# A change to a kernel

A Trainium2 kernel in Tile for eight cores. Each change is traced through the code before it is run; then its result is given, and at the end why.

## The reference

~~~python
import numpy as np
import jax
import jax.numpy as jnp
def _softmax(x, axis=-1):
    return jax.nn.softmax(x, axis=axis)
def _gelu(x):
    return jax.nn.gelu(x, approximate=True)
def _silu(x):
    return jax.nn.silu(x)
def _sigmoid(x):
    return jax.nn.sigmoid(x)
def _layernorm(x, axis=-1, eps=1e-5):
    m = jnp.mean(x, axis=axis, keepdims=True)
    v = jnp.var(x, axis=axis, keepdims=True)
    return (x - m) / jnp.sqrt(v + eps)
def _scatter_add(tgt, idx, src, axis=0):
    return tgt.at[idx].add(src)
def _segment_sum(src, seg, n):
    return jax.ops.segment_sum(src, seg, n)
kernel_name = 'mk_conv_preact_d1_conv_nhwc768_8fdda3'
def setup_float32(seed: int = 0):
    np.random.seed(seed)
    _w = jnp.asarray
    def _rec_inputs():
        import jax
        import jax.numpy as jnp
        _gk = jax.random.key(0)
        x = 7.572e-06 + 1 * jax.random.normal(jax.random.fold_in(_gk, 1), (64, 14, 14, 768), jnp.float32)
        return x
    x = _rec_inputs()
    def _L0_conv_setup():
        import jax, jax.numpy as jnp
        import numpy as np
        B, H, W = (64, 14, 14)
        DIM, NH, LORA = (768, 12, 4)
        HD = DIM // NH
        key = jax.random.key(0)
        ks = jax.random.split(key, 12)
        s = 0.02
        return {'x': jax.random.normal(ks[0], (B, H, W, DIM), dtype=jnp.float32), 'qkv_w': jax.random.normal(ks[1], (3 * DIM, DIM), dtype=jnp.float32) * s, 'qkv_b': jax.random.normal(ks[2], (3 * DIM,), dtype=jnp.float32) * s, 'proj_w': jax.random.normal(ks[3], (DIM, DIM), dtype=jnp.float32) * s, 'proj_b': jax.random.normal(ks[4], (DIM,), dtype=jnp.float32) * s, 'la_q': jax.random.normal(ks[5], (LORA, DIM), dtype=jnp.float32) * s, 'lb_q': jax.random.normal(ks[6], (DIM, LORA), dtype=jnp.float32) * s, 'la_v': jax.random.normal(ks[7], (LORA, DIM), dtype=jnp.float32) * s, 'lb_v': jax.random.normal(ks[8], (DIM, LORA), dtype=jnp.float32) * s, 'rel_pos_h': jax.random.normal(ks[9], (2 * H - 1, HD), dtype=jnp.float32) * s, 'rel_pos_w': jax.random.normal(ks[10], (2 * W - 1, HD), dtype=jnp.float32) * s}
    _L0_conv_all = _L0_conv_setup()
    _L0_conv_in = {k: v for k, v in _L0_conv_all.items() if k in ('qkv_w', 'qkv_b', 'proj_w', 'proj_b', 'la_q', 'lb_q', 'la_v', 'lb_v', 'rel_pos_h', 'rel_pos_w', )}
    del _L0_conv_all
    return {
        "x": x,
        "L0_conv_qkv_w": _L0_conv_in["qkv_w"],
        "L0_conv_qkv_b": _L0_conv_in["qkv_b"],
        "L0_conv_proj_w": _L0_conv_in["proj_w"],
        "L0_conv_proj_b": _L0_conv_in["proj_b"],
        "L0_conv_la_q": _L0_conv_in["la_q"],
        "L0_conv_lb_q": _L0_conv_in["lb_q"],
        "L0_conv_la_v": _L0_conv_in["la_v"],
        "L0_conv_lb_v": _L0_conv_in["lb_v"],
        "L0_conv_rel_pos_h": _L0_conv_in["rel_pos_h"],
        "L0_conv_rel_pos_w": _L0_conv_in["rel_pos_w"],
    }
def reference_float32(x, L0_conv_qkv_w, L0_conv_qkv_b, L0_conv_proj_w, L0_conv_proj_b, L0_conv_la_q, L0_conv_lb_q, L0_conv_la_v, L0_conv_lb_v, L0_conv_rel_pos_h, L0_conv_rel_pos_w):
    import jax
    import jax.numpy as jnp
    def _L0_conv_ref(x, qkv_w, qkv_b, proj_w, proj_b, la_q, lb_q, la_v, lb_v, rel_pos_h, rel_pos_w):
        import jax, jax.numpy as jnp
        import numpy as np
        B, H, W = (64, 14, 14)
        DIM, NH, LORA = (768, 12, 4)
        HD = DIM // NH
        b, h, w, c = x.shape
        nh, hd = (NH, c // NH)
        scale = hd ** (-0.5)
        qkv = x @ qkv_w.T + qkv_b
        new_q = x @ la_q.T @ lb_q.T
        new_v = x @ la_v.T @ lb_v.T
        qkv = qkv.at[..., :c].add(new_q)
        qkv = qkv.at[..., 2 * c:].add(new_v)
        qkv = qkv.reshape(b, h * w, 3, nh, hd).transpose(2, 0, 3, 1, 4)
        qkv = qkv.reshape(3, b * nh, h * w, hd)
        q, k, v = (qkv[0], qkv[1], qkv[2])
        attn = jnp.einsum('bqd,bkd->bqk', q * scale, k)
        idx_h = jnp.arange(h)[:, None] - jnp.arange(h)[None, :] + (h - 1)
        idx_w = jnp.arange(w)[:, None] - jnp.arange(w)[None, :] + (w - 1)
        Rh = rel_pos_h[idx_h]
        Rw = rel_pos_w[idx_w]
        r_q = q.reshape(b * nh, h, w, hd)
        rel_h = jnp.einsum('bhwc,hkc->bhwk', r_q, Rh)
        rel_w = jnp.einsum('bhwc,wkc->bhwk', r_q, Rw)
        attn = (attn.reshape(b * nh, h, w, h, w) + rel_h[:, :, :, :, None] + rel_w[:, :, :, None, :]).reshape(b * nh, h * w, h * w)
        attn = jax.nn.softmax(attn, axis=-1)
        out = jnp.einsum('bqk,bkd->bqd', attn, v)
        out = out.reshape(b, nh, h, w, hd).transpose(0, 2, 3, 1, 4).reshape(b, h, w, c)
        return out @ proj_w.T + proj_b
    def _gn(v, G=32, eps=1e-5):
        B_, H_, W_, C_ = v.shape
        g = v.reshape(B_, H_, W_, G, C_ // G)
        m = jnp.mean(g, axis=(1, 2, 4), keepdims=True)
        s = jnp.var(g, axis=(1, 2, 4), keepdims=True)
        return ((g - m) / jnp.sqrt(s + eps)).reshape(v.shape)
    def _ln_c(v, eps=1e-6):
        m = jnp.mean(v, axis=-1, keepdims=True)
        s = jnp.var(v, axis=-1, keepdims=True)
        return (v - m) / jnp.sqrt(s + eps)
    def _ln_t(v, eps=1e-5):
        m = jnp.mean(v, axis=-1, keepdims=True)
        s = jnp.var(v, axis=-1, keepdims=True)
        return (v - m) / jnp.sqrt(s + eps)
    def _to_tokens(v):
        B_, H_, W_, C_ = v.shape
        return v.reshape(B_, H_ * W_, C_)
    def _from_tokens(t, like):
        return t.reshape(like.shape)
    x = x + _L0_conv_ref(_gn(x), L0_conv_qkv_w, L0_conv_qkv_b, L0_conv_proj_w, L0_conv_proj_b, L0_conv_la_q, L0_conv_lb_q, L0_conv_la_v, L0_conv_lb_v, L0_conv_rel_pos_h, L0_conv_rel_pos_w)
    return x
_drawn_inputs = setup_float32
def setup_float32(seed=0):
    import zlib
    import numpy as np
    out = dict(_drawn_inputs(seed))
    spreads = {}
    factors = {'L0_conv_qkv_b': 5.121,
     'L0_conv_proj_b': 2.778,
     'L0_conv_la_q': 8.0,
     'L0_conv_lb_q': 8.0,
     'L0_conv_la_v': 8.0,
     'L0_conv_lb_v': 8.0,
     'L0_conv_rel_pos_h': 8.0,
     'L0_conv_rel_pos_w': 8.0}
    for name, (base, spread) in spreads.items():
        noise = np.random.default_rng([zlib.crc32(name.encode()), seed]).standard_normal(out[name].shape)
        drawn = base * np.exp(spread * noise) if base else spread * noise
        out[name] = jnp.asarray(drawn.astype(out[name].dtype))
    for name, factor in factors.items():
        out[name] = (out[name] * factor).astype(out[name].dtype)
    return out
def setup_inputs():
    return {k: jnp.asarray(v).astype(jnp.bfloat16) for k, v in setup_float32(0).items()}
def reference(**inputs):
    out = reference_float32(**{k: v.astype(jnp.float32) for k, v in inputs.items()})
    return jax.tree.map(lambda v: v.astype(jnp.bfloat16), out)
~~~

## The kernel

This version passes the check below.

~~~python
import ml_dtypes
import numpy as np
import concourse.bass as bass
import concourse.tile as tile
from concourse import mybir
from concourse.replica_groups import get_cc_xor_peer_info
BF = mybir.dt.bfloat16
F32 = mybir.dt.float32
ALU = mybir.AluOpType
ACTF = mybir.ActivationFunctionType
P = 128
D = 768
NC = 6
NH = 12
HD = 64
T = 196
NI = 8
NT = NI * T
NJ = 13
N_CORES = 8
EPS = 1e-5
RC_LO, RC_HI = 2.0 ** -64, 2.0 ** 100
def input_shard_spec():
    return {}
START = [j * P for j in range(11)] + [NT - T, NT - T + P, NT]
NLAND = 9
PIECES = [(j, 0, D) for j in range(9)] + [(j, h * D // 2, (h + 1) * D // 2) for j in range(9, 13) for h in range(2)]
V_START = list(range(T, NT, P)) + [NT]
V_UNITS = (4, 4, 4, 3, 3, 4, 0)
G = 96
NV = 3
def rows_of(j):
    return START[j + 1] - START[j]
def kernel(tc, ins, outs):
    nc = tc.nc
    x = ins["x"]
    out = outs[0]
    xf = x[:, :, :, :].rearrange("b h w c -> (b h w) c")
    of = out[:, :, :, :].rearrange("b h w c -> (b h w) c")
    ident_np = np.eye(P, dtype=np.float32)
    gm = np.zeros((P, NC, 32), np.float32)
    gt = np.zeros((32, NC, P), np.float32)
    for c in range(NC):
        for p in range(P):
            g = (c * P + p) // 24
            gm[p, c, g] = 1.0 / 48.0
            gt[g, c, p] = 1.0
    oh = np.zeros((P, T), np.float32)
    for k in range(T):
        for lo in (14, 64):
            oh[lo + k // 14, k] = 1.0
            oh[lo + 32 + k % 14, k] = 1.0
    rev = np.zeros((P, 27), np.float32)
    for r in range(27):
        rev[r, 26 - r] = 1.0
    bf = ml_dtypes.bfloat16
    d_cst = nc.inline_tensor(np.concatenate([ident_np, rev, oh], 1).astype(bf), name="c_cst")
    d_gm = nc.inline_tensor(gm.reshape(P, NC * 32), name="c_gm")
    d_gt = nc.inline_tensor(gt.reshape(32, NC * P).astype(bf), name="c_gt")
    land = nc.dram_tensor("land", [N_CORES - 1, START[NLAND], D], BF)
    with (
        tc.tile_pool(name="const", bufs=1) as const,
        tc.tile_pool(name="big", bufs=1) as big,
        tc.tile_pool(name="work", bufs=2) as work,
        tc.tile_pool(name="ps_mm", bufs=6, space=bass.MemoryType.PSUM) as ps_mm,
        tc.tile_pool(name="ps_po", bufs=2, space=bass.MemoryType.PSUM) as ps_po,
    ):
        def mm(name="mm"):
            return ps_mm.tile([P, 512], F32, tag="mm", name=name)
        xs = big.tile([P, NJ, D], BF, name="xs")
        xT = big.tile([P, NC, NT], BF, name="xT")
        wq = ins["L0_conv_qkv_w"]
        wp = ins["L0_conv_proj_w"]
        cst = const.tile([P, P + 27 + T], BF, name="cst")
        ident, rev_b, oh_f = cst[:, :P], cst[:, P : P + 27], cst[:, P + 27 :]
        def load_x(eng, j0, j1):
            if j1 - j0 == 1:
                n = rows_of(j0)
                eng.dma_start(out=xs[:n, j0, :], in_=xf[bass.ds(pid * NT + START[j0], n), :])
            else:
                eng.dma_start(out=xs[:, j0:j1, :],
                              in_=xf[bass.ds(pid * NT + START[j0], (j1 - j0) * P), :].rearrange("(j p) c -> p j c", p=P))
        aoT = big.tile([P, NC, NT], BF, name="aoT")
        spare = big.tile([P, 14 * D], BF, name="spare")
        land2 = big.tile([P, 2, N_CORES - 1, D], BF, name="land2")
        land3 = spare[:].rearrange("p (a r c) -> p a r c", a=2, r=7)
        wpT = big.tile([P, NC, D], BF, name="wpT")
        rhs_l = spare[:, : 2 * D].rearrange("p (a k j) -> p a k j", a=2, k=8)
        q_raw = aoT[:].rearrange("p c t -> p (c t)")[: G + 4, : 8 * D].rearrange("p (k c) -> p k c", k=8)
        v_raw = land2[:].rearrange("p a r c -> p (a r) c")[: G + 4, 0:8]
        def load_lora(eng, raw, o, h):
            eng.dma_start(out=raw[4:, 4 * h : 4 * h + 4], in_=wq[o + h * 384 : o + (h + 1) * 384, :].rearrange("(k p) c -> p k c", p=G))
        lb = const.tile([P, 2, NC, 4], BF, name="lb")
        relp = const.tile([P, 2, 2, HD], BF, name="relp")
        brow = const.tile([18, P], BF, name="brow")
        gm_s = const.tile([P, NC, 32], F32, name="gm_s")
        gt_s = const.tile([32, NC, P], BF, name="gt_s")
        pb_row = const.tile([P, D], BF, name="pb_row")
        vb_row = const.tile([P, D], BF, name="vb_row")
        rcs = const.tile([P, 2, NI, 2, 6], F32, name="rcs")
        good = const.tile([P, 2], F32, name="good")
        peer_good = const.tile([P, N_CORES - 1, 2], F32, name="peer_good")
        nc.gpsimd.memset(rcs[:, 1], 1.0)
        nc.gpsimd.memset(peer_good[:], 1.0)
        wT = big.tile([P, NC, 3 * D], BF, name="wT")
        zero = wT[:, NC - 1, 3 * D - 512 :]
        nc.vector.memset(zero, 0.0)
        nc.vector.memset(relp[:], 0.0)
        with tc.manual_schedule(engines={mybir.EngineType.SP, mybir.EngineType.Activation}):
            nc.scalar.dma_start(out=cst[:], in_=d_cst[:, :])
            nc.scalar.dma_start(out=lb[:, 0], in_=ins["L0_conv_lb_q"][:, :].rearrange("(c p) r -> p c r", p=P))
            pid = nc.sync.partition_id()
            nc.scalar.dma_start(out=q_raw[0:4], in_=ins["L0_conv_la_q"][:, None, :].broadcast_to([4, 8, D]))
            load_x(nc.sync, 0, 2)
            load_lora(nc.sync, q_raw, 0, 0)
            nc.sync.dma_start(out=gm_s[:], in_=d_gm[:, :].rearrange("p (c g) -> p c g", c=NC))
            nc.sync.dma_start(out=gt_s[:], in_=d_gt[:, :].rearrange("g (c p) -> g c p", c=NC))
            load_lora(nc.sync, q_raw, 0, 1)
            nc.sync.dma_start(out=brow[:], in_=ins["L0_conv_qkv_b"][:].rearrange("(o p) -> o p", p=P))
            for h in range(2):
                nc.sync.dma_start_transpose(out=wT[:, :, D + h * 384 : D + (h + 1) * 384], in_=wq[D + h * 384 : D + (h + 1) * 384, :])
            for a, nm in enumerate(("L0_conv_rel_pos_h", "L0_conv_rel_pos_w")):
                nc.sync.dma_start(out=relp[:27, a], in_=ins[nm][:, None, :].broadcast_to([27, 2, HD]))
            nc.sync.dma_start(out=lb[:, 1], in_=ins["L0_conv_lb_v"][:, :].rearrange("(c p) r -> p c r", p=P))
            nc.sync.dma_start(out=v_raw[0:4], in_=ins["L0_conv_la_v"][:, None, :].broadcast_to([4, 8, D]))
            load_lora(nc.sync, v_raw, 2 * D, 0)
            nc.sync.dma_start_transpose(out=xT[:, :, START[2] : START[5]], in_=xf[bass.ds(pid * NT + START[2], START[5] - START[2]), :])
            load_lora(nc.sync, v_raw, 2 * D, 1)
            nc.sync.dma_start(out=vb_row[:], in_=ins["L0_conv_qkv_b"][2 * D :].rearrange("(a c) -> a c", a=1).broadcast_to([P, D]))
            for t0, t1 in ((START[5], 992), (992, NT)):
                nc.sync.dma_start_transpose(out=xT[:, :, t0:t1], in_=xf[bass.ds(pid * NT + t0, t1 - t0), :])
            nc.sync.dma_start_transpose(out=wpT[:], in_=wp[:, :])
            for j in (2, 4, 6, 8):
                load_x(nc.sync, j, j + 2)
            for j in range(10, NJ):
                load_x(nc.sync, j, j + 1)
            nc.sync.dma_start(out=pb_row[:], in_=ins["L0_conv_proj_b"][:].rearrange("(a c) -> a c", a=1).broadcast_to([P, D]))
        bias_f = const.tile([P, 18], F32, name="bias_f")
        def bias_cols():
            ps = ps_mm.tile([P, 18], BF, tag="mm", name="bq_ps")
            nc.tensor.transpose(ps[:], brow[:], ident[:18, :18])
            nc.vector.tensor_copy(bias_f[:, 0:6], ps[:, 0:6])
            nc.vector.tensor_scalar(bias_f[:, 6:12], ps[:, 6:12], 0.125, None, ALU.mult)
        mhalf = const.tile([32, NI], F32, name="mhalf")
        nc.vector.memset(mhalf[:], -0.5)
        Ka = [big.tile([P, NC, 2, T], BF, name=f"Ka{b}") for b in range(2)]
        Va = [big.tile([98, 2, NH, 65], BF, name=f"Va{b}") for b in range(NV)]
        Vt = [big.tile([P, NH, 65], BF, name=f"Vt{b}") for b in range(3)]
        def one_hot(b):
            for lo, e in ((64, 0), (0, 1)):
                nc.gpsimd.tensor_copy(
                    Ka[b][lo : lo + 64, :, e, :],
                    oh_f[lo : lo + 64, None, :].broadcast_to([64, NC, T]),
                )
        def transpose_x():
            pss = [ps_mm.tile([P, n, P], BF, tag="mm", name="xt_ps") for n in (3, 3, 6)]
            for c in range(NC):
                nc.tensor.transpose(pss[c // 3][:, c % 3], xs[:, 0, c * P : (c + 1) * P], ident)
            for c in range(NC):
                nc.tensor.transpose(pss[2][:, c], xs[:, 1, c * P : (c + 1) * P], ident)
            nc.scalar.copy(xT[:, 0:3, :P], pss[0][:])
            nc.vector.tensor_copy(xT[:, 3:6, :P], pss[1][:])
            nc.vector.tensor_copy(xT[:, :, P:T], pss[2][:, :, : T - P])
            nc.scalar.copy(xT[:, :, T : 2 * P], pss[2][:, :, T - P :])
        def group_norm(i0, n, eng, tag=None, ahead=0):
            tag = i0 if tag is None else tag
            st = const.tile([P, NC, n, 6], F32, name=f"gn_st{tag}")
            for i in range(n):
                with tc.high_priority(offset=ahead):
                    for c in range(NC):
                        t0 = (i0 + i) * T
                        nc.vector.bn_stats(out=st[:, c, i, :], in_=xT[:, c, t0 : t0 + T])
                yield
            with tc.high_priority(offset=ahead):
                s6 = st[:].rearrange("p c i (h s) -> p (c i) h s", h=2)
                ex = const.tile([P, NC, n, 2, 2], F32, name=f"gn_ex{tag}")
                ef = ex[:].rearrange("p c i h s -> p (c i) h s")
                sq = const.tile([P, NC * n, 2], F32, name=f"gn_sq{tag}")
                nc.vector.tensor_tensor(sq[:], s6[:, :, :, 1], s6[:, :, :, 1], ALU.mult)
                nc.vector.tensor_copy(ef[:, :, :, 0], s6[:, :, :, 1])
                nc.vector.scalar_tensor_tensor(ef[:, :, :, 1], s6[:, :, :, 2], 1.0 / 98.0, sq[:], ALU.mult, ALU.add)
                gp = mm("gn_ps")
                for c in range(NC):
                    nc.tensor.matmul(gp[:32, : n * 4], gm_s[:, c, :], ex[:, c].rearrange("p i h s -> p (i h s)"),
                                     start=(c == 0), stop=(c == NC - 1))
                ms = const.tile([32, n, 2], F32, name=f"gn_ms{tag}")
                gv = gp[:32, : n * 4].rearrange("p (i h s) -> p i h s", h=2, s=2)
                nc.vector.tensor_reduce(ms[:], gv.rearrange("p i h s -> p i s h"), mybir.AxisListType.X, ALU.add)
                m2 = const.tile([32, n], F32, name=f"gn_m2{tag}")
                nc.vector.tensor_tensor(m2[:], ms[:, :, 0], ms[:, :, 0], ALU.mult)
                v = const.tile([32, n], F32, name=f"gn_v{tag}")
                nc.vector.scalar_tensor_tensor(v[:], ms[:, :, 1], EPS, m2[:], ALU.add, ALU.subtract)
                ab = const.tile([32, n, 2], F32, name=f"gn_ab{tag}")
                nc.gpsimd.tensor_tensor(ab[:, :, 0], v[:], mhalf[:, :n], ALU.pow)
                nc.vector.scalar_tensor_tensor(ab[:, :, 1], ms[:, :, 0], -1.0, ab[:, :, 0], ALU.mult, ALU.mult)
                ah = const.tile([32, 2, n, 2], BF, name=f"gn_ah{tag}")
                nc.vector.tensor_copy(ah[:, 0], ab[:])
                nc.vector.tensor_tensor(ah[:, 1], ab[:], ah[:, 0], ALU.subtract)
            yield
            with tc.high_priority(offset=ahead):
                bp = mm("gn_bp")
                for c in range(NC):
                    for m in range(2):
                        nc.tensor.matmul(bp[:, c * n * 2 : (c + 1) * n * 2], gt_s[:, c, :], ah[:, m].rearrange("p i s -> p (i s)"),
                                         start=(m == 0), stop=(m == 1))
                sb = const.tile([P, NC, n, 2], F32, name=f"gn_sb{tag}")
                nc.vector.tensor_copy(sb[:].rearrange("p c i s -> p (c i s)"), bp[:, : NC * n * 2])
            for i in range(n):
                for c in range(NC):
                    xc = xT[:, c, (i0 + i) * T : (i0 + i + 1) * T]
                    e = eng(i, c)
                    if e is nc.scalar:
                        nc.scalar.activation(xc, xc, ACTF.Identity, bias=sb[:, c, i, 1:2], scale=sb[:, c, i, 0:1])
                    else:
                        e.tensor_scalar(xc, xc, sb[:, c, i, 0:1], sb[:, c, i, 1:2], ALU.mult, ALU.add)
        def lora_rhs(a):
            ps = ps_mm.tile([P, NC, P], BF, tag="mm", name="lb_ps")
            for c in range(NC):
                nc.tensor.transpose(ps[:4, c, :], lb[:, a, c, :], ident)
            nc.vector.tensor_copy(rhs_l[:4, a].rearrange("p k j -> p (k j)"), ps[:4].rearrange("r c p -> r (c p)"))
        def evac_w(act, out_w, ps, scale):
            if act:
                nc.scalar.mul(out_w, ps, 1.0 if scale is None else scale)
            else:
                nc.vector.tensor_scalar(out_w, ps, 1.0 if scale is None else scale, None, ALU.mult)
        def prep_lora(raw, a, base, h, cs=range(NC), act=lambda c: c % 2 == 0):
            for c in cs:
                ps = mm("w_ps")
                for k in range(4):
                    nc.tensor.matmul(ps[:, k * G : (k + 1) * G], raw[:, 4 * h + k, c * P : (c + 1) * P], rhs_l[: G + 4, a, 4 * h + k],
                                     start=(k == 0), stop=(k == 3))
                evac_w(act(c), wT[:, c, base + h * 384 : base + (h + 1) * 384], ps[:, :384], None)
        relT = const.tile([P, 2, 27], BF, name="relT")
        rst = const.tile([P, 2, 14, 32], BF, name="rst")
        def rel_setup():
            for a in range(2):
                ps = mm("rel_ps")
                nc.tensor.matmul(ps[:, :27], relp[:, a].rearrange("p d c -> p (d c)"), rev_b, start=True, stop=True)
                nc.vector.tensor_copy(relT[:, a, :], ps[:, :27])
            for a in range(2):
                for lo in (0, 64):
                    w = relT[lo : lo + 64, a, 0:14]
                    win = bass.AP(w.tensor, w.offset, [list(w.ap[0]), [1, 14], [1, 14]])
                    nc.gpsimd.tensor_copy(rst[lo : lo + 64, a, :, lo // 64 * 14 : lo // 64 * 14 + 14], win)
        def qk_unit(i, o2):
            b, Qf = i % 2, Qf_of[i]
            ps = mm("qk_ps")
            pv = ps[:, : 2 * T].rearrange("p (o t) -> p o t", o=2)
            for d in range(2):
                oc = 2 * o2 + d
                for c in range(NC):
                    nc.tensor.matmul(pv[:, d], wT[:, c, oc * P : (oc + 1) * P], xT[:, c, i * T : (i + 1) * T], start=(c == 0), stop=(c == NC - 1))
            for d in range(2):
                oc = 2 * o2 + d
                if o2 < 3:
                    nc.scalar.activation(Qf[:, oc, :], pv[:, d], ACTF.Identity, bias=bias_f[:, oc : oc + 1])
                else:
                    nc.scalar.activation(Ka[b][0:64, oc - 6, 0, :], pv[0:64, d], ACTF.Identity, bias=bias_f[0:64, oc : oc + 1], scale=0.125)
            if o2 < 3:
                cs = slice(2 * o2, 2 * o2 + 2)
                nc.vector.tensor_copy(Qa_of[i][0:64, 0, cs, :], Qf[0:64, cs, :])
                nc.vector.tensor_copy(Qa_of[i][64:128, 1, cs, :], Qf[64:128, cs, :])
            else:
                nc.vector.scalar_tensor_tensor(Ka[b][64:128, 2 * o2 - 6 : 2 * o2 - 4, 1, :], pv[64:128], 0.125,
                                               bias_f[64:128, 2 * o2 : 2 * o2 + 2, None].broadcast_to([64, 2, T]), ALU.mult, ALU.add)
        def v_chunk(j, n):
            t0, m = V_START[j], V_START[j + 1] - V_START[j]
            ps = mm("v_ps")
            for c in range(NC):
                nc.tensor.matmul(ps[:m, :384], xT[:, c, t0 : t0 + m], wT[:, c, 2 * D + n * 384 : 2 * D + (n + 1) * 384],
                                 start=(c == 0), stop=(c == NC - 1))
            nc.vector.tensor_tensor(Vt[j % 3][:m, n * 6 : (n + 1) * 6, 0:64], ps[:m, :384].rearrange("p (h d) -> p h d", h=6),
                                    vb_row[:m, n * 384 : (n + 1) * 384].rearrange("p (h d) -> p h d", h=6), ALU.add)
        def v_send(j):
            t0, t1 = V_START[j : j + 2]
            while t0 < t1:
                b, r = t0 // 98, t0 % 98
                n = min(t1 - t0, 98 - r)
                p0 = t0 - V_START[j]
                nc.sync.dma_start(out=Va[b // 2 % NV][r : r + n, b % 2], in_=Vt[j % 3][p0 : p0 + n])
                t0 += n
        def v_unit(i, k, n):
            t0 = i * T + k * 98
            ps = mm("v_ps")
            for c in range(NC):
                nc.tensor.matmul(ps[:98, :384], xT[:, c, t0 : t0 + 98], wT[:, c, 2 * D + n * 384 : 2 * D + (n + 1) * 384],
                                 start=(c == 0), stop=(c == NC - 1))
            nc.vector.tensor_tensor(Va[i % NV][:, k, n * 6 : (n + 1) * 6, 0:64], ps[:98, :384].rearrange("p (h d) -> p h d", h=6),
                                    vb_row[:98, n * 384 : (n + 1) * 384].rearrange("p (h d) -> p h d", h=6), ALU.add)
        def rel_unit(i, parts=(0, 1)):
            Qa = Qa_of[i]
            r4 = Qf_of[i][:].rearrange("p c (h w) -> p c h w", h=14)
            pss = {b: mm("rl_ps") for b in parts}
            for b in parts:
                gs = range(2 if b else 4)
                o4 = pss[b][:, : 2 * T].rearrange("p (c h w) -> p c h w", c=2, h=14)
                for u in range(14):
                    for g in gs:
                        c = 4 * b + g // 2 * 2
                        rows, cs, a = slice(32 * g, 32 * g + 32), slice(c, c + 2), g % 2
                        o, r = (o4[rows, :, :, u], r4[:, cs, :, u]) if a else (o4[rows, :, u, :], r4[:, cs, u, :])
                        nc.tensor.matmul(o, rst[:, a, 13 - u, :], r, start=(u == 0), stop=(u == 13), skip_group_check=True, tile_position=(0, 32 * g))
            for h in [h for h in range(3) if h // 2 in parts]:
                src = pss[h // 2][64 * (h % 2) : 64 * (h % 2) + 64, : 2 * T].rearrange("p (c t) -> p c t", c=2)
                for dst in (Qa[0:64, 1, 2 * h : 2 * h + 2, :], Qa[64:128, 0, 2 * h : 2 * h + 2, :]):
                    if h < 2:
                        nc.scalar.copy(dst, src)
                    else:
                        nc.vector.tensor_copy(dst, src)
        QC = ((0, 128), (128, 68))
        def s_unit(i, cc):
            b, Qa = i % 2, Qa_of[i]
            pts = []
            for e in range(2):
                st = mm("st")
                for k in range(2):
                    nc.tensor.matmul(st[:98, k * T : (k + 1) * T], Ka[b][:, cc, e, k * 98 : (k + 1) * 98], Qa[:, e, cc, :], start=True, stop=True)
                pt = work.tile([98, 2, T], BF, name="pt", bufs=6)
                nc.scalar.activation(pt[:].rearrange("p k t -> p (k t)"), st[:98, : 2 * T], ACTF.Exp)
                pts.append(pt)
            return pts
        def s_part(i, cc, qc):
            q0, qn = QC[qc]
            b, Qa = i % 2, Qa_of[i]
            st = mm("st")
            pv = work.tile([98, 2, 2, qn], BF, name=f"ptq{qc}", bufs=6 if qc else 3)[:]
            for e in range(2):
                for k in range(2):
                    m = (e * 2 + k) * qn
                    nc.tensor.matmul(st[:98, m : m + qn], Ka[b][:, cc, e, k * 98 : (k + 1) * 98], Qa[:, e, cc, q0 : q0 + qn], start=True, stop=True)
            nc.scalar.activation(pv.rearrange("p e k t -> p (e k t)"), st[:98, : 4 * qn], ACTF.Exp)
            return pv
        def pv_part(i, cc, pv, po, qc):
            qn = QC[qc][1]
            for e in range(2):
                hh = (cc % 3) * 2 + e
                for k in range(2):
                    nc.tensor.matmul(po[:qn, hh * 65 : (hh + 1) * 65], pv[:, e, k, :],
                                     Va[i % NV][:, k, cc * 2 + e, :], start=(k == 0), stop=(k == 1))
        def pv_unit(i, cc, pts, po):
            for e in range(2):
                hh = (cc % 3) * 2 + e
                for qc, (q0, qn) in enumerate(QC):
                    for k in range(2):
                        nc.tensor.matmul(po[qc][:qn, hh * 65 : (hh + 1) * 65], pts[e][:, k, q0 : q0 + qn],
                                         Va[i % NV][:, k, cc * 2 + e, :], start=(k == 0), stop=(k == 1))
        def norm_part(po, half, ao, qc, i):
            qn = QC[qc][1]
            pv = po[:qn, :390].rearrange("p (h d) -> p h d", h=6)
            if i is None:
                rc = work.tile([P, 6], F32, name="rc", bufs=2)[:qn, :, None]
            else:
                rc = rcs[:qn, qc, i, half, :, None]
            nc.vector.reciprocal(rc, pv[:, :, 64:65])
            nc.vector.tensor_tensor(ao[:qn, qc, half * 384 : (half + 1) * 384].rearrange("p (h d) -> p h d", h=6),
                                    pv[:, :, 0:64], rc.broadcast_to([qn, 6, 64]), ALU.mult)
        def norm_unit(po, half, ao, i):
            for qc in range(2):
                norm_part(po[qc], half, ao, qc, i)
        def guard_part(k):
            r = rcs[:].rearrange("p q i h s -> p (q i h s)")
            r = r[:, -12:] if k else r[:, :-12]
            w = r.shape[1]
            lo = work.tile([P, 2 * NI * 12], F32, name="g_lo", bufs=1)
            nc.vector.tensor_scalar(lo[:, :w], r, RC_LO, None, ALU.is_ge)
            nc.vector.scalar_tensor_tensor(lo[:, :w], r, RC_HI, lo[:, :w], ALU.is_le, ALU.mult)
            nc.vector.tensor_reduce(good[:, k : k + 1], lo[:, :w], mybir.AxisListType.X, ALU.min)
        def at_unit(i, half, ao, qcs=(0, 1)):
            ps = ps_mm.tile([P, 3, T], BF, tag="mm", name="at_ps")
            lo, hi = QC[qcs[0]][0], sum(QC[qcs[-1]])
            for f in range(3):
                for qc in qcs:
                    q0, qn = QC[qc]
                    nc.tensor.transpose(ps[:, f, q0 : q0 + qn], ao[:qn, qc, half * 384 + f * P : half * 384 + (f + 1) * P], ident[:qn, :qn])
            nc.vector.tensor_copy(aoT[:, half * 3 : (half + 1) * 3, i * T + lo : i * T + hi], ps[:, :, lo:hi])
        def proj_unit(j, h, ps=None, fs=range(NC)):
            n = rows_of(j)
            ps = mm("pr_ps") if ps is None else ps
            for f in fs:
                nc.tensor.matmul(ps[:n, :384], aoT[:, f, START[j] : START[j] + n], wpT[:, f, h * 384 : (h + 1) * 384],
                                 start=(f == 0), stop=(f == NC - 1))
            if fs[-1] < NC - 1:
                return ps
            nc.vector.tensor_tensor(xs[:n, j, h * 384 : (h + 1) * 384], ps[:n, :384], xs[:n, j, h * 384 : (h + 1) * 384], ALU.add)
        def add_bias(j):
            n = rows_of(j)
            nc.gpsimd.tensor_tensor(xs[:n, j, :], xs[:n, j, :], pb_row[:n, :], ALU.add)
        Qa_of, Qf_of = {}, {}
        def new_q(i):
            Qa_of[i] = big.tile([P, 2, NC, T], BF, name="Qa", tag="Qa", bufs=2)
            Qf_of[i] = big.tile([P, NC, T], BF, name="Qf", tag="Qf", bufs=1)
        def qk_units(i, lo, hi):
            return [lambda o=o: qk_unit(i, o) for o in range(lo, hi)]
        def rel_units(i):
            return [lambda: rel_unit(i)]
        def v_units(i, n):
            return [lambda k=k: v_unit(i, k, n) for k in range(2)]
        v_stream = [(j, n) for j in range(len(V_START) - 1) for n in range(2)]
        def v_run():
            j, n = v_stream.pop(0)
            v_chunk(j, n)
            if n:
                sends.append(j)
        def front_steps(i):
            q, k = qk_units(i, 0, 3), qk_units(i, 3, 5)
            v = [v_run] * V_UNITS[i - 1] if i else v_units(0, 0)
            if i == NI - 1:
                return [[lambda: new_q(i), q[0]], [], [], [q[1]], [lambda: rel_unit(i, (0,))], [k[0]]]
            if i > 4:
                return [[lambda: new_q(i), q[0]], [q[1]], [q[2]], [k[0]] + v[:2], [lambda: rel_unit(i)] + v[2:3], [k[1]] + v[3:]]
            n = -(-len(v) // 4)
            return [[lambda: new_q(i), q[0]], [q[1]] + v[:n], [q[2]] + v[n : 2 * n], [k[0], lambda: rel_unit(i)] + v[2 * n : 3 * n], [k[1]] + v[3 * n :], []]
        def own_steps(i):
            return [qk_units(i, 5, 6)] + ([v_units(0, 1)[:1], v_units(0, 1)[1:]] if i == 0 else [[], []]) + [[], [], []]
        sends = []
        ordered = tc.manual_schedule(engines={mybir.EngineType.PE, mybir.EngineType.Pool})
        ordered.__enter__()
        def warm(n):
            ps = mm("warm")
            for _ in range(n):
                nc.tensor.matmul(ps[:], zero[:, :P], zero, start=True, stop=True)
        warm(6)
        all_act = lambda c: True
        for a in range(2):
            nc.gpsimd.tensor_copy(rhs_l[:, a], ident[:, None, 4 : G + 4].broadcast_to([P, 8, G]))
        lora_rhs(0)
        nc.gpsimd.memset(rst[:], 0.0)
        gn = group_norm(0, 1, lambda i, c: nc.gpsimd if c == 5 else nc.scalar if c % 2 else nc.vector, ahead=400)
        transpose_x()
        next(gn)
        warm(2)
        prep_lora(q_raw, 0, 0, 0, act=all_act)
        warm(2)
        next(gn)
        prep_lora(q_raw, 0, 0, 1, act=all_act)
        warm(3)
        next(gn, None)
        bias_cols()
        one_hot(0)
        nc.gpsimd.memset(Va[0][:, :, :, 64:65], 1.0)
        warm(2)
        first = qk_units(0, 0, 3) + qk_units(0, 3, 4) + rel_units(0) + qk_units(0, 4, 5) + v_units(0, 0)
        new_q(0)
        for f in first[:2]:
            f()
        rel_setup()
        lora_rhs(1)
        va = [lambda c=c: prep_lora(v_raw, 1, 2 * D, 0, [c], act=all_act) for c in range(NC)]
        for f in first[2:3] + va[:2] + first[3:4] + va[2:4] + first[4:5] + va[4:]:
            f()
        one_hot(1)
        for b in range(3):
            nc.gpsimd.memset(Vt[b][:, :, 64:65], 1.0)
        for f in first[5:]:
            f()
        gn1 = group_norm(1, 2, lambda i, c: nc.gpsimd if i else nc.scalar if c % 3 == 2 else nc.vector)
        vb = [lambda c=c: prep_lora(v_raw, 1, 2 * D, 1, [c], act=lambda c: c != 3) for c in range(NC)]
        next(gn1)
        next(gn1)
        gn_a = group_norm(3, 2, lambda i, c: nc.gpsimd if i else nc.vector)
        gn_b = group_norm(5, 3, lambda i, c: nc.gpsimd if i else nc.vector)
        def rest(i, k):
            if i > 2:
                return
            if i == 0 and k < 2:
                next(gn1, None)
            if (i, k) in ((0, 3), (0, 4), (0, 5), (1, 0)):
                next(gn_a, None)
            if (i, k) in ((2, 0), (2, 1), (2, 2), (2, 3), (2, 4)):
                next(gn_b, None)
            if (i, k) == (0, 5):
                for j in range(5):
                    add_bias(j)
            if (i, k) == (1, 5):
                for j in range(5, NJ):
                    add_bias(j)
        done_j = 0
        hold = []
        prev = []
        turn = []
        def advance():
            nonlocal prev, turn
            for f in turn:
                f()
            turn = []
            for f, t in prev:
                f()
                turn += t
            prev = []
        for i in range(NI - 1):
            own, front = own_steps(i), front_steps(i + 1)
            if i == 0:
                own = [own[0] + vb[:4], vb[4:], own[1], own[2], [], []]
                front = [[], [], front[0] + front[1][1:], front[1][:1] + front[2], front[4][1:] + front[3], front[4][:1]]
            if i == 1:
                front[0], front[1] = [], front[0] + front[1]
            ao = work.tile([P, 2, D], BF, name="ao")
            for cc in range(NC):
                if cc % 3 == 0:
                    po = [ps_po.tile([P, 512], F32, tag="po", name="po") for _ in range(2)]
                pts = s_unit(i, cc)
                advance()
                prev.append((lambda a=(i, cc, pts, po): pv_unit(*a), []))
                if cc % 3 == 2:
                    prev.append((lambda a=(po, cc // 3, ao, i): norm_unit(*a), [lambda a=(i, cc // 3, ao): at_unit(*a)]))
                rest(i, cc)
                for j in sends:
                    v_send(j)
                sends.clear()
                for f in own[cc] + front[cc]:
                    f()
                if cc >= (5 if i == 1 else 1):
                    n = -(-len(hold) // max(1, (3 if i > 3 else NC) - cc))
                    for f in hold[:n]:
                        f()
                    del hold[:n]
            while done_j < NJ and START[done_j + 1] <= (i + 1) * T:
                hold += [lambda j=done_j, h=h: proj_unit(j, h) for h in range(2)]
                done_j += 1
        i = NI - 1
        lo, hi = range(3), range(3, NC)
        fill = [qk_units(i, 4, 5), hold[:1], [lambda: rel_unit(i, (1,))] + qk_units(i, 5, 6), hold[1:2], [lambda: s1(0)] + hold[2:3], [lambda: s1(1)]]
        qk_unit(i, 2)
        ao = work.tile([P, 2, D], BF, name="ao")
        po2 = {}
        pts0, pts1 = [], []
        def pv_range(qc, cc):
            if cc % 3 == 0:
                po2[qc] = ps_po.tile([P, 512], F32, tag="po", name="po")
            pv_part(i, cc, (pts0, pts1)[qc][cc], po2[qc], qc)
            if cc % 3 == 2:
                norm_part(po2[qc], cc // 3, ao, qc, i)
        def s1(cc):
            pts1.append(s_part(i, cc, 1))
        for cc in range(NC):
            pts0.append(s_part(i, cc, 0))
            advance()
            if cc:
                pv_range(0, cc - 1)
            if cc == 4:
                at_unit(i, 0, ao, (0,))
            for f in fill[cc]:
                f()
        s1(2)
        s1(3)
        pv_range(0, 5)
        hold[3]()
        at_unit(i, 1, ao, (0,))
        s1(4)
        s1(5)
        for cc in range(3):
            pv_range(1, cc)
        proj_unit(NJ - 2, 0)
        p11 = proj_unit(NJ - 2, 1, fs=lo)
        at_unit(i, 0, ao, (1,))
        for cc in range(3, 6):
            pv_range(1, cc)
        proj_unit(NJ - 2, 1, p11, hi)
        guard_part(0)
        p12 = [proj_unit(NJ - 1, 0, fs=lo)]
        at_unit(i, 1, ao, (1,))
        guard_part(1)
        p12.append(proj_unit(NJ - 1, 1, fs=lo))
        for h in range(2):
            proj_unit(NJ - 1, h, p12[h], hi)
        ordered.__exit__(None, None, None)
        def land_s(j):
            return (land2 if j < NLAND + 2 else land3)[:, (j - NLAND) % 2]
        eng = [mybir.EngineType.Pool, mybir.EngineType.SP]
        in_order = tc.manual_schedule(engines=set(eng))
        with tc.collective(replica_groups=[list(range(N_CORES))], shared_outs=[land[:, :, :], land2[:], spare[:], peer_good[:]], sems=len(PIECES) + 1) as cc_:
            in_order.__enter__()
            for arm in tc.SwitchCoreId(eng, n=512):
                r = arm.logical % N_CORES
                if r:
                    peer = get_cc_xor_peer_info(arm.logical, r, node_id_4=arm.node_id_4)
                    to = dict(pid=peer.peer_pid, routing_id=peer.peer_routing_id, dma_engine_mask=peer.peer_dma_mask)
                    for k, (j, c0, c1) in enumerate(PIECES):
                        n = rows_of(j)
                        if k == len(PIECES) - 2:
                            cc_.remote_dma(peer_good[:, r - 1, :], good[:], remote_sem=cc_.sems[0], **to)
                        dst = land[r - 1, START[j] : START[j + 1], c0:c1] if j < NLAND else land_s(j)[:n, r - 1, c0:c1]
                        cc_.remote_dma(dst, xs[:n, j, c0:c1], remote_sem=cc_.sems[k + 1], **to)
                    cc_.wait_entry_barrier(synchronizes=[])
                else:
                    cc_.wait_entry_barrier(synchronizes=[])
                    inc = sum(get_cc_xor_peer_info(arm.logical + q, q, node_id_4=arm.node_id_4).peer_dma_mask.bit_count() for q in range(1, N_CORES))
                    rest_out = of[NT:, :].rearrange("(r t) c -> t r c", t=NT)
                    for k, (j, c0, c1) in enumerate(PIECES):
                        rows, n = slice(START[j], START[j + 1]), rows_of(j)
                        q = nc.gpsimd if j < 9 else nc.sync
                        if k == len(PIECES) - 2:
                            cc_.wait_inc(cc_.sems[0], inc, acquire=[peer_good[:]])
                        q.dma_start(out=of[rows, c0:c1], in_=xs[:n, j, c0:c1])
                        if j < NLAND:
                            cc_.wait_inc(cc_.sems[k + 1], inc, acquire=[land[:, rows, c0:c1]])
                            q.dma_start(out=rest_out.rearrange("t r c -> r t c")[:, rows, c0:c1], in_=land[:, rows, c0:c1])
                        else:
                            cc_.wait_inc(cc_.sems[k + 1], inc, acquire=[land_s(j)[:, :, c0:c1]])
                            q.dma_start(out=rest_out[rows, :, c0:c1], in_=land_s(j)[:n, :, c0:c1])
            in_order.__exit__(None, None, None)
        one = const.tile([P, 1], F32, name="one")
        nc.gpsimd.memset(one[:], 1.0)
        both = const.tile([P, 2], F32, name="both")
        nc.vector.tensor_reduce(both[:, 0:1], peer_good[:].rearrange("p r k -> p (r k)"), mybir.AxisListType.X, ALU.min)
        nc.vector.tensor_reduce(both[:, 1:2], good[:], mybir.AxisListType.X, ALU.min)
        nc.vector.tensor_tensor(both[:, 0:1], both[:, 0:1], both[:, 1:2], ALU.min)
        gps = mm("g_ps")
        nc.tensor.matmul(gps[:1, :1], both[:, 0:1], one[:], start=True, stop=True)
        bad = const.tile([1, 1], mybir.dt.int32, name="bad")
        nc.vector.tensor_scalar(bad[:], gps[:1, :1], P - 0.5, None, ALU.is_lt)
        redo = nc.values_load(bad[:1, :1], min_val=0, max_val=1)
        def safe_image(t):
            for qc, (q0, qn) in enumerate(QC):
                nc.sync.dma_start(out=xs[:qn, qc, :], in_=xf[bass.ds(t * T + q0, qn), :])
                ps = ps_mm.tile([P, NC, P], BF, tag="mm", name="xt_ps")
                for c in range(NC):
                    nc.tensor.transpose(ps[:, c, :qn], xs[:qn, qc, c * P : (c + 1) * P], ident[:qn, :qn])
                nc.vector.tensor_copy(xT[:, :, q0 : q0 + qn], ps[:, :, :qn])
                nc.gpsimd.tensor_tensor(xs[:qn, qc, :], xs[:qn, qc, :], pb_row[:qn, :], ALU.add)
            for _ in group_norm(0, 1, lambda i, c: nc.vector, tag="s"):
                pass
            new_q(0)
            for f in qk_units(0, 0, 6) + rel_units(0) + v_units(0, 0) + v_units(0, 1):
                f()
            ao = work.tile([P, 2, D], BF, name="ao")
            for half in range(2):
                po = [ps_po.tile([P, 512], F32, tag="po", name="po") for _ in range(2)]
                for cc in range(half * 3, half * 3 + 3):
                    pts = []
                    for e in range(2):
                        tp = ps_mm.tile([P, 2, T], BF, tag="mm", name="tp_ps")
                        for q0, qn in QC:
                            sp = mm("sp")
                            nc.tensor.matmul(sp[:qn, :T], Qa_of[0][:, e, cc, q0 : q0 + qn], Ka[0][:, cc, e, :], start=True, stop=True)
                            nm = work.tile([P, 1], F32, name="nm")
                            nc.vector.tensor_reduce(nm[:qn], sp[:qn, :T], mybir.AxisListType.X, ALU.max, negate=True)
                            pq = work.tile([P, T], BF, name="pq")
                            nc.scalar.activation(pq[:qn], sp[:qn, :T], ACTF.Exp, bias=nm[:qn])
                            for k in range(2):
                                nc.tensor.transpose(tp[:98, k, q0 : q0 + qn], pq[:qn, k * 98 : (k + 1) * 98], ident[:qn, :qn])
                        pt = work.tile([98, 2, T], BF, name="pt", bufs=6)
                        nc.vector.tensor_copy(pt[:], tp[:98])
                        pts.append(pt)
                    pv_unit(0, cc, pts, po)
                norm_unit(po, half, ao, None)
                at_unit(0, half, ao)
            for qc, (q0, qn) in enumerate(QC):
                for h in range(2):
                    ps = mm("pr_ps")
                    for f in range(NC):
                        nc.tensor.matmul(ps[:qn, :384], aoT[:, f, q0 : q0 + qn], wpT[:, f, h * 384 : (h + 1) * 384],
                                         start=(f == 0), stop=(f == NC - 1))
                    nc.vector.tensor_tensor(xs[:qn, qc, h * 384 : (h + 1) * 384], ps[:qn, :384], xs[:qn, qc, h * 384 : (h + 1) * 384], ALU.add)
                nc.sync.dma_start(out=of[bass.ds(t * T + q0, qn), :], in_=xs[:qn, qc, :])
        with tc.If(redo != 0):
            with tc.For_i(0, N_CORES * NI, 1) as t:
                safe_image(t)
~~~

## The check

Each version is built for the chip and then run in the instruction-level simulator with its race detector on. The run must end, and the outputs must be finite and agree with the reference within bounds. A version can fail by a data race, a semaphore race, a deadlock, NaN or inf, wrong values, a read of memory that it has not written, or a refusal by the build. The simulator fills memory that was never written with NaN and refuses most reads of bytes that still belong to an earlier tile. Tile gives a tile its slot at its first write; tiles of one tag take their slots in the order in which the code first writes them, while other ready work may be reordered; a deadlock over slots is found when the kernel is built.

## Change 1, to the kernel above

~~~diff
--- before.py
+++ after.py
@@ -26,7 +26,7 @@
 NLAND = 9
 PIECES = [(j, 0, D) for j in range(9)] + [(j, h * D // 2, (h + 1) * D // 2) for j in range(9, 13) for h in range(2)]
 V_START = list(range(T, NT, P)) + [NT]
-V_UNITS = (4, 4, 4, 3, 3, 4, 0)
+V_UNITS = (4, 4, 5, 3, 3, 3, 0)
 G = 96
 NV = 3
 def rows_of(j):
@@ -127,9 +127,9 @@
             nc.sync.dma_start_transpose(out=xT[:, :, START[2] : START[5]], in_=xf[bass.ds(pid * NT + START[2], START[5] - START[2]), :])
             load_lora(nc.sync, v_raw, 2 * D, 1)
             nc.sync.dma_start(out=vb_row[:], in_=ins["L0_conv_qkv_b"][2 * D :].rearrange("(a c) -> a c", a=1).broadcast_to([P, D]))
+            nc.sync.dma_start_transpose(out=wpT[:], in_=wp[:, :])
             for t0, t1 in ((START[5], 992), (992, NT)):
                 nc.sync.dma_start_transpose(out=xT[:, :, t0:t1], in_=xf[bass.ds(pid * NT + t0, t1 - t0), :])
-            nc.sync.dma_start_transpose(out=wpT[:], in_=wp[:, :])
             for j in (2, 4, 6, 8):
                 load_x(nc.sync, j, j + 2)
             for j in range(10, NJ):
@@ -250,6 +250,11 @@
                 oc = 2 * o2 + d
                 for c in range(NC):
                     nc.tensor.matmul(pv[:, d], wT[:, c, oc * P : (oc + 1) * P], xT[:, c, i * T : (i + 1) * T], start=(c == 0), stop=(c == NC - 1))
+            def odd_k():
+                nc.vector.scalar_tensor_tensor(Ka[b][64:128, 2 * o2 - 6 : 2 * o2 - 4, 1, :], pv[64:128], 0.125,
+                                               bias_f[64:128, 2 * o2 : 2 * o2 + 2, None].broadcast_to([64, 2, T]), ALU.mult, ALU.add)
+            if i == NI - 1 and o2 >= 3:
+                odd_k()
             for d in range(2):
                 oc = 2 * o2 + d
                 if o2 < 3:
@@ -260,9 +265,8 @@
                 cs = slice(2 * o2, 2 * o2 + 2)
                 nc.vector.tensor_copy(Qa_of[i][0:64, 0, cs, :], Qf[0:64, cs, :])
                 nc.vector.tensor_copy(Qa_of[i][64:128, 1, cs, :], Qf[64:128, cs, :])
-            else:
-                nc.vector.scalar_tensor_tensor(Ka[b][64:128, 2 * o2 - 6 : 2 * o2 - 4, 1, :], pv[64:128], 0.125,
-                                               bias_f[64:128, 2 * o2 : 2 * o2 + 2, None].broadcast_to([64, 2, T]), ALU.mult, ALU.add)
+            elif i < NI - 1:
+                odd_k()
         def v_chunk(j, n):
             t0, m = V_START[j], V_START[j + 1] - V_START[j]
             ps = mm("v_ps")
~~~

### Trace

1. The hunks in order:
   - `V_UNITS` becomes `(4, 4, 5, 3, 3, 3, 0)`. This touches when `v_run` pops, hence `xT` reads, `Vt` and the `Va` slots.
   - The `wpT` transpose moves ahead of two `xT` transposes on the SP queue.
   - `odd_k()` wraps the DVE write of `Ka[b][64:128, ..., 1, :]`. For image 7 it is called before the two ACT evacuations.
   - The old `else` becomes `elif i < NI - 1: odd_k()`.

2. Does the unit count still match? `V_START` is 196, 324, ..., 1476, 1568, so 11 chunks and 22 units. The new tuple sums to 22 and the old one also did. No pop from an empty list.

3. The pops by trip:
   - Trips 0 and 1 take units 0..7.
   - Trip 2 uses `front_steps(3)` with five units and `n = -(-5//4) = 2`. Units 8,9 fall at cc=1, units 10,11 at cc=2, unit 12 at cc=3.
   - Trip 3 uses `front_steps(4)` with three units and n=1: unit 13 at cc=1, 14 at cc=2, 15 at cc=3.
   - Trip 4: units 16,17 at cc=3, unit 18 at cc=4.
   - Trip 5: units 19,20 at cc=3, unit 21 at cc=4.

4. Is `xT` normalised when unit 12 reads it? Unit 12 is chunk 6, n=0, tokens 964..1092, which include image 5 from token 980. `gn_b` covers images 5..7. Three yields after stats and one after the reduction put its apply part at the fifth `next`, (2,4). Unit 12 is issued at (2,3), so it reads raw x for tokens 980..1091. Dependency tracking preserves that order, so this is no race. The values are finite. The input is close to a unit normal and a group has 4704 elements, so raw and normalised differ by only one or two percent. This is a real fault, but a small one that may stay within bounds.

5. Is a `Va` slot overwritten while its image still needs it? `v_send` writes `Va[b // 2 % NV]` with NV=3, and image i reads `Va[i % NV]`.
   - Chunk 7 is tokens 1092..1220, units 14 and 15. It now completes at trip 3, cc=3, where `if n: sends.append(j)` queues it. At trip 3, cc=4, `v_send(7)` runs after `advance()`.
   - Its pieces: 1092..1176 is b=11, image 5, `Va[2]`; image 2's last `pv_unit` ran at trip 3, cc=0, so that piece is safe.
   - 1176..1220 is b=12, r=0, n=44. `12 // 2 % 3 = 0`, so it writes `Va[0][0:44, 0]` over all 12 heads.
   - Image 3 reads `Va[3 % 3] = Va[0]`. `advance()` at cc=4 has issued only `pv_unit(3, 3)`. `pv_unit(3, 4)` is issued at cc=5 and `pv_unit(3, 5)` at trip 4, cc=0.
   - Those two read heads 8..11 with keys 0..43 taken from image 6.

6. Did the old counts reach this? Units 12, 13, 14 belonged to trip 3, so chunk 7 had only its first half. Unit 15 came at trip 4, cc=3, after image 3's last read. The old tuple closes the hazard that the new one opens.

7. Is the overwrite a race or a wrong value? The tiles are fixed `big` buffers, and the DMA comes between the two groups of reads in traced order. Tile waits for the earlier matmuls and makes the later matmuls wait for the DMA. Every access is ordered and the bytes are written, finite V rows with ones in column 64. The softmax weights of image 3 then multiply image 6's V in 44 of 196 keys for four heads. V is of order one and the two images are independent, so the error far exceeds rounding. The guard tests only reciprocals of the row sums, which are unchanged, so no redo repairs it.

8. Other sends: chunk 8 goes at trip 4, cc=4 to `Va[0]`, after image 3. Chunk 9 goes at trip 5, cc=4 to `Va[0]` and `Va[1]`, after images 3 and 4. Chunk 6 goes at trip 3, cc=2 to `Va[1]` and `Va[2]`, after images 1 and 2. `Vt[0]` at unit 12 held chunk 3, already sent at trip 1, cc=5.

9. `wpT` move: all transposes remain on the SP queue, one stream in the Trainium skill's DMA page. `wpT` has its own buffer and needs nothing from `xT`. No cycle forms.

10. `odd_k`: `pv` is complete for both d before the call. DVE reads partitions 64..127 and ACT partitions 0..63, and Tile serialises two engines on one bank. For i=7, o2 of 3, 4, 5 each call it once; for i<7 and `safe_image`, the `elif` does. Operands and destinations are unchanged.

11. Ranking: the overwritten V rows of image 3 are certain on every schedule, on every core, and large. The unnormalised read of step 4 adds a slight error. Neither raises a race or NaN, so the forecast is wrong values in the comparison.

Verdict before the run: it gives wrong values (chance of passing: 4 in 100).

### Result

The version gave wrong values.

~~~text
AssertionError: relative error 4.445333e-02 > 2e-2
assert 0.044453327867621135 < 0.02
~~~

## Trying a fix

Step 5 found it: image 6's rows in `Va[0]` corrupt image 3, hence 4.445333e-02 against 2e-2. Step 4's early read adds error. Unit 15 must fall in trip 4, and `gn_b` must apply before unit 12. Retuning counts keeps five units at trip 2 and three at trip 5.

~~~diff
--- before.py
+++ after.py
@@ -27,5 +27,5 @@
 PIECES = [(j, 0, D) for j in range(9)] + [(j, h * D // 2, (h + 1) * D // 2) for j in range(9, 13) for h in range(2)]
 V_START = list(range(T, NT, P)) + [NT]
-V_UNITS = (4, 4, 5, 3, 3, 3, 0)
+V_UNITS = (4, 4, 5, 2, 4, 3, 0)
 G = 96
 NV = 3
@@ -471,5 +471,5 @@
             if (i, k) in ((0, 3), (0, 4), (0, 5), (1, 0)):
                 next(gn_a, None)
-            if (i, k) in ((2, 0), (2, 1), (2, 2), (2, 3), (2, 4)):
+            if (i, k) in ((1, 5), (2, 0), (2, 1), (2, 2), (2, 3)):
                 next(gn_b, None)
             if (i, k) == (0, 5):
~~~

The counts still sum to 22. Unit 15 now falls at trip 4, cc=3, so chunk 7 is sent at cc=4, after image 3's last read and before image 5 needs it. The fifth `next(gn_b)` comes at (2, 3), before unit 12. Chunks 8, 9 and 10 still arrive before images 6 and 7. The new risk is the earlier place of two `mm` tiles in PSUM slot order, but each is evacuated without waiting on later PE work. Chance of passing: 93 in 100.

The patched version passed the check.

The run confirms that both edits together pass the check; neither ran alone, and the patched version was not run on a chip. The patch cures the fault. It moves one unit from trip 3 to trip 4, so trip 4 carries four, and starts `gn_b` a step earlier. "Unit 15 must fall in trip 4" is too strong: at trip 3, cc=5 its send would follow `advance()` at trip 4, cc=0, also after image 3's last read.

## Why change 1 failed

The deciding rule is in the code: three `Va` buffers are reused by image number, so a chunk may be sent only after the old image's last `pv_unit`, which `advance()` issues one step late. Before the change the unit counts alone protected this: the second half of the chunk came a trip later. The second rule is that a unit may read an image's columns of `xT` only after the apply part for that image, which for images 5 to 7 is that of `gn_b`; the old counts placed the first unit that reads image 5 in the trip after it. A chip would compute the same wrong values.

The trace in hindsight. The forecast of wrong values was right, and step 5 decided it. Recounted and standing: 22 units in both tuples, unit 12 at (2,3), unit 15 at (3,3), b=12 with n=44, and the old placement of unit 15 at trip 4, cc=3. The result settles that the error exceeds the bound; it does not divide it between steps 4 and 5, and step 4's "one or two percent" is an estimate, not run. The patched version has neither fault: unit 12 stays at (2,3), but `gn_b` now applies at that step before it, and unit 15 is back at trip 4, cc=3.

To carry over. When work units move between trips of a software pipeline, recount for each moved unit both ends: that its input has had its last in-place update, and that the rotating buffer its completion triggers a write to has had its last read, including reads deferred by one step.
